# A change to a kernel

A Trainium2 kernel in raw Bass. Each change is traced through the code before it is run; then its result is given, and at the end why.

## The inputs

The reference program's inputs, by name, type and shape:

~~~text
x: float32 [16, 112, 256]
ctx_1024: float32 [16, 375, 256]
L0_xattn_Wq: float32 [256, 256]
L0_xattn_bq: float32 [256]
L0_xattn_Wk: float32 [256, 256]
L0_xattn_bk: float32 [256]
L0_xattn_Wv: float32 [256, 256]
L0_xattn_bv: float32 [256]
L0_xattn_Wo: float32 [256, 256]
L0_xattn_bo: float32 [256]
L0_ffn_classifier_weight: float32 [40, 256]
L0_ffn_e_score_correction_bias: float32 [40]
L0_ffn_gate_up_proj: float32 [40, 256, 256]
L0_ffn_down_proj: float32 [32, 256, 128]
L1_xattn_Wq: float32 [256, 256]
L1_xattn_bq: float32 [256]
L1_xattn_Wk: float32 [256, 256]
L1_xattn_bk: float32 [256]
L1_xattn_Wv: float32 [256, 256]
L1_xattn_bv: float32 [256]
L1_xattn_Wp: float32 [256, 256]
L1_xattn_bp: float32 [256]
L1_ffn_w_gate: float32 [704, 256]
L1_ffn_w_up: float32 [704, 256]
L1_ffn_w_down: float32 [256, 704]
~~~

## The kernel

This version passes the check below. Parts that the changes do not touch are left out, as marked.

~~~python
import numpy as np
import concourse.bass as bass
from concourse import mybir
from contextlib import ExitStack
F32 = mybir.dt.float32
F16 = mybir.dt.float16
U32 = mybir.dt.uint32
ALU = mybir.AluOpType
ACT = mybir.ActivationFunctionType
AX_X = mybir.AxisListType.X
B, S, D = 16, 112, 256
M = 375
KC = 125
NJ = M // KC
H, HD = 16, 16
C2 = D // 128
PAIRS = H // 2
GT, GI = 4, 4
ER, EZ, TOPK, EI = 32, 8, 6, 128
ET = ER + EZ
# ... lines 21 to 23 left out
CT = CB * S
FI = 704
FCH = [128] * 5 + [64]
# ... lines 27 to 32 stand in the diff
NW16 = 3 * 6 * D // 16 // B
EPS = 1e-5
PRED = 1.0 - 2.0 ** -22
# ... lines 36 to 42 left out
class Chain:
    def __init__(self, eng, sem):
        self.eng, self.sem, self.base, self.i, self.per, self.k = eng, sem, 0, None, 0, 0
# ... lines 46 to 51 left out
    def link(self, ins):
        ins.then_inc(self.sem, 1)
        self.k += 1
        if self.i is None:
            self.base += 1
            self.k = 0
            self.eng.wait_ge(self.sem, self.base)
        else:
            self.eng.wait_ge(self.sem, self.i * self.per + (self.base + self.k))
class Tally:
# ... lines 62 to 66 left out
    def step(self, n=1):
        self.eng.reg_add(self.reg, self.reg, n)
def build(nc, x, ctxT, attn, wc, ebias, powers, wgu, wdn, fg, fu, fd, out):
    ctx = ExitStack()
    with ctx:
        def sb(name, shape, dt=F32):
            return ctx.enter_context(nc.sbuf_tensor(name, shape, dt))
        def sem(name):
            return ctx.enter_context(nc.semaphore(name))
        kscr = nc.dram_tensor("kscr", (B, C2, 128, 2, M), F16, kind="Internal").ap()
        qscr = nc.dram_tensor("qscr", (B, C2, 128, 2, S), F16, kind="Internal").ap()
        X = sb("X", [S, B * D])
        ident = sb("ident", [128, 128])
        ident16 = sb("ident16", [128, 128], F16)
        wq = [sb(f"wq{l}", [128, C2, D]) for l in (0, 1)]
# ... lines 82 to 84 left out
        bqk = [sb(f"bqk{l}", [128, 2 * C2]) for l in (0, 1)]
        bv_sb = [sb(f"bv{l}", [128, C2]) for l in (0, 1)]
        bo_sb = [sb(f"bo{l}", [128, D]) for l in (0, 1)]
        ctx_sb = [sb(f"ctx{p}", [128, C2, M]) for p in (0, 1)]
# ... lines 89 to 91 left out
        mv = sb("mv", [128, 2 * B])
        var, nt, rstd = (sb(n, [128, B]) for n in ("var", "nt", "rstd"))
        xn = [sb(f"xn{p}", [128, D]) for p in (0, 1)]
        xT = [sb(f"xT{p}", [128, C2, S]) for p in (0, 1)]
        ksp = [sb(f"ksp{p}", [128, C2, 2, M], F16) for p in (0, 1)]
        qsp = [sb(f"qsp{p}", [128, C2, 2, S], F16) for p in (0, 1)]
        Kp = sb("Kp", [128, NR * PAIRS * M], F16)
        Qz = sb("Qz", [128, NR * PAIRS * 2 * S], F16)
# ... lines 100 to 109 left out
        xT2 = sb("xT2", [128, C2, B * S])
        wc_sb = sb("wc_sb", [128, C2, ET])
        eb_sb = sb("eb_sb", [128, ET])
        W = sb("W", [128, B * ET])
# ... lines 114 to 130 left out
        spare = Pr[0][:, :, :, :].rearrange("r j h q -> r (j h q)")
        probs, biased, gt, eq, cu, c2 = (spare[0:S, B * ET * n:B * ET * (n + 1)].rearrange("q (b e) -> q b e", e=ET)
                                         for n in range(6))
        spare1 = Pr[1][:, :, :, :].rearrange("r j h q -> r (j h q)")
        hfirst, hrest = ([spare1[:, CT * (2 * n + p):CT * (2 * n + p + 1)] for p in (0, 1)] for n in (0, 1))
        sg, hf, qh = (spare1[:, FI * n:FI * (n + 1)] for n in range(3))
        xq = spare1[:, 3 * FI:3 * FI + D]
        xqT = spare1[:, 3 * FI + D:3 * FI + D + C2 * S].rearrange("p (c q) -> p c q", c=C2)
        hT = spare1[:, 3 * FI + D + C2 * S:3 * FI + D + (C2 + 6) * S].rearrange("p (c q) -> p c q", c=6)
        kfull = [spare1[:, CH * CT + C2 * M * n:CH * CT + C2 * M * (n + 1)].rearrange("p (c m) -> p c m", c=C2)
                 for n in (0, 1)]
        at = 3 * FI + D + (C2 + 6) * S
        qrh, qch = (spare1[:, at + FI * n:at + FI * (n + 1)] for n in range(2))
        at += 2 * FI
# ... lines 145 to 150 stand in the diff
        LG0, LGW = 2 * 512, 64
        first_weights_loaded = sem("first_weights_loaded")
        x_loaded = sem("x_loaded")
# ... lines 154 to 162 left out
        x_normalised = sem("x_normalised")
        x_is_turned = sem("x_is_turned")
        xT_copied = sem("xT_copied")
        keys_projected = sem("keys_projected")
        queries_projected = sem("queries_projected")
        keys_high_ready = sem("keys_high_ready")
        keys_low_ready = sem("keys_low_ready")
        queries_high_ready = sem("queries_high_ready")
        queries_low_ready = sem("queries_low_ready")
        split_stored = [sem(f"split_stored{p}") for p in (0, 1)]
        kq_loaded = [sem(f"kq_loaded{r}") for r in range(NR)]
        values_ctx_loaded = [sem(f"values_ctx_loaded{p}") for p in (0, 1)]
# ... lines 175 to 182 left out
        col_scores_ready = sem("col_scores_ready")
# ... lines 184 to 186 left out
        out_projected = sem("out_projected")
        residual_added = sem("residual_added")
        sums_copied = sem("sums_copied")
# ... lines 190 to 195 stand in the diff
        logits_ready = sem("logits_ready")
        logits_shifted = sem("logits_shifted")
        tokens_routed = sem("tokens_routed")
# ... lines 199 to 245 left out
        def qslot(s):
            return (0, 1, 0)[s]
# ... lines 248 to 252 left out
        def _(sp):
            for par in (0, 1):
                sp.sem_inc(split_stored[par], 16)
            def load_ctx(b, par):
                sp.dma_start(ctx_sb[par][:, :, :].rearrange("p c m -> p (c m)"),
                             ctxT[bass.ds(b, 1)].rearrange("b p n -> p (b n)")).then_inc(ctx_loaded[par], 16)
            def weight(dst, src, done):
                sp.dma_start(dst[:, :, :], src.rearrange("(c p) o -> p c o", p=128)).then_inc(done, 16)
# ... lines 261 to 264 left out
            sp.dma_start(bqk[0][:, :], attn[0]["bqk"]).then_inc(first_weights_loaded, 16)
            load_ctx(1, 1)
            for l in (0, 1):
                a = attn[l]
                if l == 1:
                    weight(wq[1], a["wq"], weights_loaded)
                    weight(wk[1], a["wk"], weights_loaded)
                    sp.dma_start(bqk[1][:, :], a["bqk"]).then_inc(weights_loaded, 16)
# ... lines 273 to 285 left out
            def store_keys(b, n, par):
                for ready in (keys_high_ready, keys_low_ready):
                    sp.wait_ge(ready, n)
                sp.dma_start(kscr[bass.ds(b, 1)].rearrange("b c p s m -> p (b c) (s m)"),
                             ksp[par][:, :, :, :].rearrange("p c s m -> p c (s m)")).then_inc(split_stored[par], 16)
            def store_queries(b, n, par):
                for ready in (queries_high_ready, queries_low_ready):
                    sp.wait_ge(ready, n)
                sp.dma_start(qscr[bass.ds(b, 1)].rearrange("b c p s m -> p (b c) (s m)"),
                             qsp[par][:, :, :, :].rearrange("p c s m -> p c (s m)")).then_inc(split_stored[par], 16)
            for l in (0, 1):
# ... lines 297 to 313 stand in the diff
                    for part in (0, 1):
# ... lines 315 to 324 stand in the diff
                    load_ctx(2, 0)
                    with sp.Fori(0, B // 2 - 2) as i:
                        for par in (0, 1):
                            sp.wait_ge(keys_projected, i * 2 + (par + 3))
                            load_ctx(i * 2 + (par + 3), 1 - par)
                            store_keys(i * 2 + par, i * 2 + (par + 2), par)
                            store_queries(i * 2 + par, i * 2 + (par + 2), par)
                    sp.wait_ge(keys_projected, B - 1)
                    load_ctx(B - 1, 1)
                    sp.wait_ge(padding_set, 7)
                    for b in range(B - 4, B):
                        store_keys(b, b + 2, b % 2)
# ... lines 337 to 353 stand in the diff
                        sp.wait_ge(values_projected, 2 * (B * l + b + 1))
                        load_values_ctx(b + 2, b % 2)
# ... lines 356 to 362 stand in the diff
                        sp.dma_start(wgu_sb[e % NE][:, :, :], wgu[e].rearrange("(c p) o -> p c o", p=128)).then_inc(
                            gate_up_weights_loaded[e % NE], 16)
                        sp.dma_start(wdn_sb[e % NE][:, :], wdn[e]).then_inc(down_weights_loaded[e % NE], 16)
# ... lines 366 to 370 left out
                    sp.wait_ge(keys_projected, B + 2)
                    load_ctx(2, 0)
                    with sp.Fori(0, B // 2 - 2) as i:
                        for par in (0, 1):
                            sp.wait_ge(keys_projected, i * 2 + (B + par + 3))
                            load_ctx(i * 2 + (par + 3), 1 - par)
                            store_keys(i * 2 + par, i * 2 + (B + par + 2), par)
                    sp.wait_ge(keys_projected, 2 * B - 1)
# ... lines 379 to 384 stand in the diff
            with sp.Fori(0, B) as i:
                sp.wait_ge(ffn_added, i + 1)
# ... lines 387 to 389 left out
        def _(pool):
            nc.gpsimd.memset(onecol[:, :], 1.0).then_inc(constants_set, 1)
            nc.gpsimd.memset(warm[:, :], 0.0).then_inc(constants_set, 1)
            nc.gpsimd.memset(ident[:, :], 0.0).then_inc(ident_ready, 1)
# ... lines 394 to 400 left out
            nc.gpsimd.memset(Qz[:, :], 0.0).then_inc(padding_set, 1)
# ... lines 402 to 404 left out
            nc.gpsimd.memset(fq[64:128, 5 * D:6 * D], 0.0).then_inc(padding_set, 1)
            nc.gpsimd.memset(fq[64:128, 11 * D:12 * D], 0.0).then_inc(padding_set, 1)
# ... lines 407 to 413 stand in the diff
            pool.wait_ge(weights_loaded, NW)
            add_bias(0)
            def quantise_weights(b):
# ... lines 417 to 423 left out
                P.tensor_tensor(blocks(qrw), blocks(w0), spread(rcw[b % 2]), ALU.mult).then_inc(pool_link, 1)
                pool.wait_ge(pool_link, 7 * b + 1)
                P.tensor_tensor(qcw, qrw, qrw, ALU.mult).then_inc(pool_link, 1)
                pool.wait_ge(pool_link, 7 * b + 2)
                P.tensor_scalar(qtw, qcw, 4.0, 1.0, ALU.is_ge, ALU.add)
                P.tensor_scalar(qcw, qcw, 16.0, 1.0, ALU.is_ge, ALU.add).then_inc(pool_link, 1)
                pool.wait_ge(pool_link, 7 * b + 3)
                P.tensor_tensor(qcw, qcw, qtw, ALU.mult).then_inc(pool_link, 1)
                pool.wait_ge(pool_link, 7 * b + 4)
                P.tensor_scalar(qrw, qrw, PRED, None, ALU.mult)
                P.tensor_scalar(qcw, qcw, MAGIC, None, ALU.mult).then_inc(pool_link, 1)
                pool.wait_ge(pool_link, 7 * b + 5)
                P.tensor_tensor(qrw, qrw, qcw, ALU.add).then_inc(pool_link, 1)
                pool.wait_ge(pool_link, 7 * b + 6)
                P.tensor_tensor(qrw, qrw, qcw, ALU.subtract).then_inc(pool_link, 1)
                pool.wait_ge(pool_link, 7 * b + 7)
                P.tensor_tensor(blocks(w0), blocks(qrw), spread(scw[b % 2]), ALU.mult).then_inc(weights_quantised, 1)
            for b in range(B):
                quantise_weights(b)
            with pool.Fori(0, B // 2) as i:
                for par in (0, 1):
                    pool.wait_ge(keys_high_ready, i * 2 + (B + par + 2))
                    nc.gpsimd.tensor_tensor(ksp[par][:, :, 1, :], kfull[par], ksp[par][:, :, 0, :],
                                            ALU.subtract).then_inc(keys_low_ready, 1)
            add_bias(1)
            G = nc.gpsimd
            def over(dst, src, factor, nb, done):
                blk = lambda t: t[0:S, 0:16 * nb].rearrange("p (b e) -> p b e", e=16)
                G.tensor_tensor(blk(dst), blk(src), factor[0:S, :].rearrange("p (b o) -> p b o", o=1).broadcast_to(
                    [S, nb, 16]), ALU.mult).then_inc(done, 1)
# ... lines 454 to 489 left out
        def _(pe):
            mm = nc.tensor.matmul
            pe.wait_ge(ident_ready, 4)
            pe.sem_inc(keys_projected, 1)
# ... lines 494 to 496 left out
            def project_keys(l, g, par, nctx):
                pe.wait_ge(ctx_loaded[par], nctx)
                wait_from(pe, keys_low_ready if l == 0 else keys_high_ready, g)
# ... lines 500 to 503 left out
                last.then_inc(keys_projected, 1)
            for l in (0, 1):
                g0 = B * l
# ... lines 507 to 510 left out
                def turn_x(g, par):
                    pe.wait_ge(x_normalised, g + 1)
                    for c in range(C2):
                        last = nc.tensor.transpose(ps[:, 6 + par, c * S:(c + 1) * S],
                                                   xn[par][0:S, 128 * c:128 * c + 128], ident[0:S, 0:S])
                    last.then_inc(x_is_turned, 1)
                def project_queries(g, par):
                    pe.wait_ge(xT_copied, g + 1)
                    if not (isinstance(g, int) and g == 0):
                        pe.wait_ge(queries_low_ready, g)
                    for m in range(C2):
                        for c in range(C2):
                            last = mm(ps[:, 4 + par, m * S:(m + 1) * S], wq[l][:, c, 128 * m:128 * m + 128],
                                      xT[par][:, c, :], start=(c == 0), stop=(c == C2 - 1))
# ... lines 525 to 551 stand in the diff
                    if p == 1 and g > 0:
                        pe.wait_ge(maxima_copied, g)
                    k0, q0 = (g % NR * PAIRS + p) * M, (g % NR * PAIRS + p) * 2 * S
                    for u in (0, 1):
                        last = mm(ps[0:S, 2 * (p % 2) + u, 0:M], Qz[0:96, q0 + u * S:q0 + (u + 1) * S],
                                  Kp[0:96, k0:k0 + M], start=True, stop=True)
                    last.then_inc(row_scores_ready, 1)
                def score_cols(g, k):
                    t, j = divmod(k, NJ)
                    if k == 0:
                        pe.wait_ge(maxima_flattened, 32 * (g + 1))
                    if g * NJ * GT + k >= 2:
                        pe.wait_ge(exps_ready, g * NJ * GT + k - 1)
                    for u in (0, 1):
                        p = 2 * t + u
                        k0, q0 = (g % NR * PAIRS + p) * M + j * KC, (g % NR * PAIRS + p) * 2 * S
                        last = mm(ps[0:KC, 4 + k % 2, u * 2 * S:(u + 1) * 2 * S],
                                  Kp[0:98, k0:k0 + KC], Qz[0:98, q0:q0 + 2 * S], start=True, stop=True)
                    last.then_inc(col_scores_ready, 1)
                def sum_values(g, t):
# ... lines 572 to 575 left out
                    for j in range(NJ):
                        pe.wait_ge(exps_ready, g * NJ * GT + NJ * t + j + 1)
# ... lines 578 to 604 left out
                def project_values(g, j, c):
                    if j == 0 and c == 0:
                        pe.wait_ge(values_ctx_loaded[g % 2], 16 * (B // 2 * l + (g - g0) // 2 + 1))
# ... lines 608 to 610 left out
                    last = mm(ps[0:KC, 7, (j % 2) * D:(j % 2 + 1) * D],
                              ctx_sb[g % 2][:, c, j * KC:(j + 1) * KC], wv[l][:, c, :],
# ... lines 613 to 615 left out
                def project_out(g):
                    pe.wait_ge(values_biased, g + 1)
                    for c in range(C2):
# ... lines 619 to 636 stand in the diff
                        elif step == "M" and b < B - 1:
                            turn_maxima(g + 1)
                        elif step == "C":
                            score_cols(g, next(cols))
                        elif step == "A":
                            sum_values(g, next(sums))
                        elif step == "S" and b > 0:
                            turn_sums(g - 1)
                        elif step == "T" and b > 0:
# ... lines 646 to 653 left out
                if l == 0:
# ... lines 655 to 687 left out
                    mm(ps[0:1, 2, 0:ER], onecol[0:S, :], used[0:S, :], start=True, stop=True).then_inc(used_by_chunks, 1)
# ... lines 689 to 697 left out
                    def gate_up(e, c, bank, done):
# ... lines 699 to 703 left out
                        last.then_inc(done, 1)
                    def down(e, h, bank, done):
# ... lines 706 to 708 left out
                        last.then_inc(done, 1)
# ... lines 710 to 730 left out
                    pe.wait_ge(keys_high_ready, 2 * B + 1)
# ... lines 732 to 762 left out
            def gate_or_up(w, bank, done):
# ... lines 764 to 768 left out
                last.then_inc(done, 1)
# ... lines 770 to 807 left out
        def _(act):
            A = nc.scalar.activation
            def keys_high(l, g, i, par):
                act.wait_ge(keys_projected, g + 2)
                act.wait_ge(split_stored[par], i * (32 - 16 * l) + (32 * (B // 2 * l) + 16))
                if l == 1:
                    act.wait_ge(keys_low_ready, g)
                    for m in range(C2):
                        A(kfull[par][:, m, :], ps[:, 4 + 2 * par + m, 0:M], ACT.Identity, bias=bqk[1][:, 2 + m:3 + m])
                for m in range(C2):
                    last = A(ksp[par][:, m, 0, :], ps[:, 4 * l + 2 * par + m, 0:M], ACT.Identity,
                             bias=bqk[l][:, 2 + m:3 + m])
                last.then_inc(keys_high_ready, 1)
            for l in (0, 1):
                g0 = B * l
# ... lines 823 to 825 left out
                    act.wait_ge(experts_done, 1)
                def x_turned(g, par):
                    act.wait_ge(x_is_turned, g + 2)
# ... lines 829 to 859 stand in the diff
                    act.wait_ge(col_scores_ready, g * NJ * GT + k + 1)
                    A(Pr[g % 2][0:KC, j, GI * t:GI * t + GI, :].rearrange("r h q -> r (h q)"),
                      ps[0:KC, 4 + k % 2, 0:GI * S], ACT.Exp, scale=scale).then_inc(exps_ready, 1)
                def values_out(g):
                    act.wait_ge(values_projected, 2 * g + 1)
                    A(Vx[g % 2][0:KC, 0:2, :, 0:HD],
                      ps[0:KC, 7, :].rearrange("r (j h d) -> r j h d", j=2, d=HD), ACT.Copy).then_inc(values_copied, 1)
                def last_values_out(g):
                    act.wait_ge(values_projected, 2 * g + 2)
                    A(Vx[g % 2][0:KC, 2, :, 0:HD], ps[0:KC, 7, 0:D].rearrange("r (h d) -> r h d", d=HD),
                      ACT.Copy).then_inc(values_copied, 1)
# ... lines 871 to 875 left out
                def sums_out(g):
                    act.wait_ge(values_summed, g + 1)
                    A(Ot[:, :, :].rearrange("r t q -> r (t q)"), ps[:, 6, 0:GT * S], ACT.Copy).then_inc(sums_copied, 1)
# ... lines 879 to 894 left out
                if l == 0:
# ... lines 896 to 898 left out
                    with act.Fori(0, B // 2) as i:
                        for par in (0, 1):
# ... lines 901 to 903 left out
                            A(xT[par][:, :, :].rearrange("p c q -> p (c q)"), ps[:, par, 0:C2 * S], ACT.Copy).then_inc(router_xT_copied, 1)
# ... lines 905 to 908 left out
                    A(probs, probs, ACT.Exp).then_inc(router_exps_ready, 1)
# ... lines 910 to 917 left out
                    A(warm[:, :], warm[:, :], ACT.Silu).then_inc(silu_table_loaded, 1)
                    act.wait_ge(silu_table_loaded, 1)
                    def first_silu(e):
                        if e < ER:
                            act.wait_ge(first_gate_up_ready, e + 1)
                            A(hfirst[e % 2], ps[:, e % 2, 0:CT], ACT.Silu).then_inc(first_silu_ready, 1)
                    def rest_silu(c):
                        rest_n.step()
                        act.wait_ge(rest_gate_up_ready, rest_n.now())
                        A(hrest[c % 2], ps[:, 2 + c % 2, 0:CT], ACT.Silu).then_inc(rest_silu_ready, 1)
# ... lines 928 to 933 left out
            for k, (w, pieces) in enumerate(TURNS):
                act.wait_ge(weights_turned, k + 1)
                a, c, _ = pieces[0]
                if w < 2:
                    n = sum(FCH[a] for a, _, _ in pieces)
                    A((fgT, fuT)[w][:, c, 128 * a:128 * a + n], ps[:, k % 2, 0:n], ACT.Copy).then_inc(weights_copied, 1)
                else:
                    n, r = len(pieces) // 2, FCH[c]
                    A(fdT[0:r, c:c + n, :], ps[0:r, k % 2, 0:256 * n].rearrange("r (c o) -> r c o", o=D),
                      ACT.Copy).then_inc(weights_copied, 1)
            def xq_turned(i):
                act.wait_ge(xq_is_turned, i + 1)
                A(xqT[:, :, :].rearrange("p c q -> p (c q)"), ps[:, 4, 0:C2 * S], ACT.Copy).then_inc(xqT_copied, 1)
            def gate(i):
                act.wait_ge(ffn_gate_ready, i + 1)
                A(sg[0:S, :].rearrange("p (a b) -> p a b", a=2), ps[0:S, 0:2, 0:FI // 2], ACT.Silu).then_inc(ffn_silu_ready, 1)
            def h_turned(i):
                act.wait_ge(hq_is_turned, i + 1)
                A(hT[:, 0:3, :].rearrange("p c q -> p (c q)"), ps[:, 5, 0:3 * S], ACT.Copy).then_inc(hqT_copied, 1)
                A(hT[:, 3:5, :].rearrange("p c q -> p (c q)"), ps[:, 6, 0:2 * S], ACT.Copy).then_inc(hqT_copied, 1)
                A(hT[0:64, 5, :], ps[0:64, 6, 2 * S:3 * S], ACT.Copy).then_inc(hqT_copied, 1)
# ... lines 955 to 967 left out
        def _(dve):
            V = nc.vector
# ... lines 970 to 992 stand in the diff
            def scale_weights(b, k):
                w0 = fq[:, 16 * NW16 * b:16 * NW16 * (b + 1)]
                if k == 0:
                    ch.link(V.tensor_reduce(amw[:, :], w0.rearrange("p (b e) -> p b e", e=16), AX_X, ALU.max,
                                            apply_absolute_value=True))
                elif k == 1:
                    if b >= 2:
                        dve.wait_ge(weights_quantised, b - 1)
                    ch.link(V.tensor_scalar(scw[b % 2][:, :], amw[:, :], 1.0 / 6.0, 1e-12, ALU.mult, ALU.max))
                else:
                    V.reciprocal(rcw[b % 2][:, :], scw[b % 2][:, :]).then_inc(weight_scales_ready, 1)
            def fp4_step(p, r, c, n, k):
                if k == 0:
                    return V.tensor_scalar(c[0:p, 0:n].bitcast(U32), r[0:p, 0:n].bitcast(U32), 0x7F800000, None,
                                           ALU.bitwise_and)
                if k == 1:
                    return V.tensor_scalar(c[0:p, 0:n], c[0:p, 0:n], 1.0, MAGIC, ALU.max, ALU.mult)
                if k == 2:
                    return V.scalar_tensor_tensor(r[0:p, 0:n], r[0:p, 0:n], PRED, c[0:p, 0:n], ALU.mult, ALU.add)
                return V.tensor_tensor(r[0:p, 0:n], r[0:p, 0:n], c[0:p, 0:n], ALU.subtract)
# ... lines 1013 to 1049 stand in the diff
                    dve.wait_ge(row_scores_ready, g * PAIRS + p + 1)
                    V.tensor_reduce(ext[0:S, 2 * p:2 * p + 2], ps[0:S, 2 * (p % 2):2 * (p % 2) + 2, 0:M],
                                    AX_X, red).then_inc(row_maximum_taken, 1)
                def split_maxima(g):
                    dve.wait_ge(row_maximum_taken, (g + 1) * PAIRS)
                    ch.link(V.tensor_scalar(mm16[0:S, 0:H], ext[0:S, :], -1.0, None, ALU.mult))
                    V.scalar_tensor_tensor(mm16[0:S, H:2 * H], ext[0:S, :], -1.0, mm16[0:S, 0:H],
                                           ALU.mult, ALU.subtract).then_inc(maxima_split, 1)
                def copy_maxima(g):
                    dve.wait_ge(maxima_turned, g + 1)
                    if g > 0:
                        dve.wait_ge(maxima_flattened, 32 * g)
                    V.tensor_copy(mT[0:2 * H, :], ps[0:2 * H, 3, 400:400 + S // 2].bitcast(F16)).then_inc(maxima_copied, 1)
                def normalise(g):
# ... lines 1064 to 1066 left out
                    V.tensor_tensor(Oq[0:S, :].rearrange("q (h d) -> q h d", d=HD), sums[:, :, 0:HD],
                                    den[0:S, :].rearrange("q (h o) -> q h o", o=1).broadcast_to([S, H, HD]),
                                    ALU.mult).then_inc(values_normalised, 1)
                def residual(g, b):
# ... lines 1071 to 1073 left out
                    V.tensor_tensor(xb, xb, ps[0:S, 7, 0:D], ALU.add).then_inc(residual_added, 1)
                    dve.wait_ge(residual_added, g + 1)
                    V.bn_stats(stats[0:S, b * 6:b * 6 + 6], xb).then_inc(stats_ready, 1)
# ... lines 1077 to 1086 stand in the diff
                        if step == "max" and b < B - 1:
                            row_maximum(g + 1, next(pairs))
                        elif step == "split" and b < B - 1:
                            split_maxima(g + 1)
                        elif step == "copy" and b < B - 1:
                            copy_maxima(g + 1)
                        elif step == "normalise" and b > 0:
# ... lines 1094 to 1100 left out
                dve.wait_ge(stats_ready, g0 + B)
                if l == 0:
                    norms(True)
                    with dve.Fori(0, B // 2) as i:
                        for par in (0, 1):
                            dve.wait_ge(router_x_turned, i * 2 + (par + 1))
                            layer_norm(i * 2 + par, xn[par]).then_inc(router_x_normalised, 1)
# ... lines 1108 to 1111 left out
                    V.tensor_tensor(probs, lg, spread(top[0:S, :]), ALU.subtract).then_inc(logits_shifted, 1)
# ... lines 1113 to 1125 left out
                    src, step = eq, 1
                    while step < ET:
# ... lines 1128 to 1130 left out
                        src, step = dst, 2 * step
# ... lines 1132 to 1136 left out
                    V.scalar_tensor_tensor(w3, probs, ESCALE, gt, ALU.mult, ALU.mult).then_inc(tokens_routed, 1)
# ... lines 1138 to 1152 left out
                    def gate(h, bank, done):
                        V.tensor_tensor(h, h, ps[:, bank, CT:2 * CT], ALU.mult).then_inc(done, 1)
                    def add(e, c, bank, done):
# ... lines 1156 to 1160 left out
                        last.then_inc(done, 1)
# ... lines 1162 to 1214 left out
            def x_scales(i, par):
                ch.link(layer_norm(i, xn[0]))
                scales(S, xn[0], amx, scx[par], rcx, NX).then_inc(x_scales_ready, 1)
# ... lines 1218 to 1220 left out
            def gate_h(i, par):
                dve.wait_ge(ffn_silu_ready, i + 1)
                dve.wait_ge(ffn_up_ready, i + 1)
                V.tensor_tensor(hf[0:S, :].rearrange("p (a b) -> p a b", a=2),
                                sg[0:S, :].rearrange("p (a b) -> p a b", a=2), ps[0:S, 2:4, 0:FI // 2],
                                ALU.mult).then_inc(h_gated, 1)
# ... lines 1227 to 1260 left out
def kernel(**inputs):
# ... lines 1262 to 1265 left out
    def give(name, a):
        a = np.ascontiguousarray(a)
        arrays[name] = a
        return nc.dram_tensor(name, a.shape, mybir.dt.from_np(a.dtype), kind="ExternalInput").ap()
# ... lines 1270 to 1273 left out
    for l, wo in ((0, "o"), (1, "p")):
        p = f"L{l}_xattn_"
        bias = np.stack([g[p + "bq"][:128], g[p + "bq"][128:], g[p + "bk"][:128], g[p + "bk"][128:]], axis=1)
# ... lines 1277 to 1290 left out
~~~

## The check

Each version is built for the chip and then run in the instruction-level simulator with its race detector on. The run must end, and the outputs must be finite and agree with the reference within bounds. A version can fail by a data race, a semaphore race, a deadlock, NaN or inf, wrong values, a read of memory that it has not written, or a refusal by the build. The simulator fills memory that was never written with NaN and refuses most reads of bytes that still belong to an earlier tile.

## Change 1, to the kernel above

~~~diff
--- before.py
+++ after.py
@@ -27,6 +27,10 @@
 NR = 4
 NE = 4
 PE_FIRST = "R R V V R V V R W R W R R R M"
+PE_FRONT = "turn project turn project turn R R project R R turn R R project R R M V V V V W W"
+DVE_FRONT = "low norm norm norm low max max max max low max max max max split low copy"
+QG = 4
+NG = B // QG
 PE_ORDER = "R R V C C V R C V C R V C R S C R C W C W R C R C T A A C C M O A A"
 DVE_ORDER = "max q max q max q max max max normalise max max split copy residual"
 ACT_ORDER = "exp exp exp exp values exp exp exp exp last exp exp turned exp exp sums"
@@ -145,6 +149,10 @@
         qrx, qcx = (spare1[:, at + D * n:at + D * (n + 1)] for n in range(2))
         fgT, fuT = (spare[:, C2 * FI * n:C2 * FI * (n + 1)].rearrange("p (c o) -> p c o", c=C2) for n in (0, 1))
         fdT = spare[:, 2 * C2 * FI:2 * C2 * FI + 6 * D].rearrange("p (c o) -> p c o", c=6)
+        xns = [spare[:, D * b:D * (b + 1)] for b in range(B)]
+        xTs = [spare1[:, C2 * QG * S * g:C2 * QG * S * (g + 1)].rearrange("p (c n) -> p c n", c=C2) for g in range(NG)]
+        qsps = xT2[:, :, :].rearrange("p c n -> p (c n)").bitcast(F16).rearrange(
+            "p (g b c s q) -> p g b c s q", g=NG, b=QG, c=C2, s=2)
         qrw, qcw, qtw = (xT2[:, 0, 16 * NW16 * n:16 * NW16 * (n + 1)] for n in range(3))
         ps = ctx.enter_context(nc.psum_tensor("ps", [128, 8, 512], F32))
         psf = ps[:, :, :].rearrange("p k n -> p (k n)")
@@ -190,6 +198,15 @@
         sums_turned = sem("sums_turned")
         values_normalised = sem("values_normalised")
         values_are_turned = sem("values_are_turned")
+        group_normalised = sem("group_normalised")
+        group_turned = sem("group_turned")
+        group_xT_copied = sem("group_xT_copied")
+        group_projected = sem("group_projected")
+        group_high_ready = sem("group_high_ready")
+        group_low_ready = sem("group_low_ready")
+        group_stored = sem("group_stored")
+        first_queries_loaded = sem("first_queries_loaded")
+        group_queries_loaded = sem("group_queries_loaded")
         router_x_normalised = sem("router_x_normalised")
         router_x_turned = sem("router_x_turned")
         router_xT_copied = sem("router_xT_copied")
@@ -297,17 +314,23 @@
                 def load_values_ctx(b, par):
                     sp.dma_start(ctx_sb[par][:, :, :].rearrange("p c m -> p (c m)"), ctxT[b]).then_inc(
                         values_ctx_loaded[par], 16)
-                def load_kq(b):
-                    k0, q0 = b % NR * PAIRS * M, b % NR * PAIRS * 2 * S
+                def load_keys(b):
+                    k0 = b % NR * PAIRS * M
                     for s in range(3):
                         kd = kscr[b, :, :, kslot(s)].rearrange("c (p r) m -> r (c p) m", r=32)
                         sp.dma_start(Kp[32 * s:32 * s + 32, k0:k0 + PAIRS * M].rearrange(
                             "r (p m) -> r p m", p=PAIRS), kd).then_inc(kq_loaded[b % NR], 16)
+                def load_queries(b0, nb, done):
+                    q0 = b0 % NR * PAIRS * 2 * S
+                    for s in range(3):
                         for a in (0, 1):
-                            qd = qscr[b, :, :, qslot(s)].rearrange("c (p a r) m -> a r (c p) m", a=2, r=HD)[a]
+                            qd = qscr[b0:b0 + nb, :, :, qslot(s)].rearrange("b c (p a r) m -> a r (b c p) m", a=2, r=HD)[a]
                             r0 = 32 * s + HD * a
-                            sp.dma_start(Qz[r0:r0 + HD, q0:q0 + PAIRS * 2 * S].rearrange(
-                                "r (p a q) -> r p a q", p=PAIRS, a=2)[:, :, a, :], qd).then_inc(kq_loaded[b % NR], 16)
+                            sp.dma_start(Qz[r0:r0 + HD, q0:q0 + nb * PAIRS * 2 * S].rearrange(
+                                "r (p a q) -> r p a q", p=nb * PAIRS, a=2)[:, :, a, :], qd).then_inc(done, 16)
+                def load_kq(b):
+                    load_keys(b)
+                    load_queries(b, 1, kq_loaded[b % NR])
                 def flatten(b):
                     sp.wait_ge(maxima_copied, B * l + b + 1)
                     q0 = b % NR * PAIRS * 2 * S
@@ -315,10 +338,9 @@
                         sp.dma_start(Qz[96 + part:97 + part, q0:q0 + PAIRS * 2 * S].rearrange("o (h q) -> o h q", q=S),
                                      mT[H * part:H * part + H, :]).then_inc(maxima_flattened, 16)
                 def load_first(b):
-                    sp.wait_ge(split_stored[b], (32 if l == 0 else 32 * (B // 2) + 16 * (B // 2) + 16) + 16)
+                    sp.wait_ge(split_stored[b], 32 + 16)
                     load_kq(b)
-                    if l == 0:
-                        sp.wait_ge(keys_projected, B + b)
+                    sp.wait_ge(keys_projected, B + b)
                     load_values_ctx(b, b)
                 if l == 0:
                     sp.wait_ge(keys_projected, 2)
@@ -337,17 +359,20 @@
                         store_queries(b, b + 2, b % 2)
                         if b in (B - 3, B - 2):
                             load_first(b - (B - 3))
+                    for par in (0, 1):
+                        sp.wait_ge(split_stored[par], 32 * (B // 2) + 16)
+                    load_kq(2)
                 else:
-                    with sp.Fori(0, B // 2 - 2) as i:
-                        for par in (0, 1):
-                            store_queries(i * 2 + par, i * 2 + (B + par + 2), par)
-                    for b in range(B - 4, B):
-                        store_queries(b, B + b + 2, b % 2)
-                        if b in (B - 3, B - 2):
-                            load_first(b - (B - 3))
-                for par in (0, 1):
-                    sp.wait_ge(split_stored[par], 32 * (B // 2) * (l + 1) + 16)
-                load_kq(2)
+                    for g in range(NG):
+                        sp.wait_ge(group_high_ready, g + 1)
+                        sp.wait_ge(group_low_ready, g + 1)
+                        sp.dma_start(qscr[QG * g:QG * (g + 1)].rearrange("b c p s m -> p (b c) (s m)"),
+                                     qsps[:, g].rearrange("p b c s q -> p (b c) (s q)")).then_inc(group_stored, 16)
+                        if g == 0:
+                            sp.wait_ge(group_stored, 16)
+                            load_queries(0, 1, first_queries_loaded)
+                        elif g == 1:
+                            load_queries(1, QG - 1, group_queries_loaded)
                 flatten(0)
                 for b in range(B - 1):
                     if b + 2 < B:
@@ -356,7 +381,10 @@
                     if b + 3 < B:
                         if b > 0:
                             sp.wait_ge(col_scores_ready, NJ * GT * (B * l + b))
-                        load_kq(b + 3)
+                        if l == 1 and b == 1:
+                            sp.wait_ge(group_stored, 16 * NG)
+                        if l == 0 or b > 0:
+                            load_kq(b + 3)
                     flatten(b + 1)
                 if l == 0:
                     def load_expert(e):
@@ -379,6 +407,15 @@
                     load_ctx(B - 1, 1)
                     for b in range(B - 4, B):
                         store_keys(b, B + b + 2, b % 2)
+                    for par in (0, 1):
+                        sp.wait_ge(split_stored[par], 48 * (B // 2) + 16)
+                    sp.wait_ge(col_scores_ready, NJ * GT * B)
+                    for b in range(NR):
+                        load_keys(b)
+                    sp.wait_ge(keys_projected, 2 * B)
+                    for b in (0, 1):
+                        sp.dma_start(ctx_sb[b][:, :, :].rearrange("p c m -> p (c m)"), ctxT[b]).then_inc(
+                            values_ctx_loaded[b], 16)
                     for e in range(NE, ER):
                         sp.wait_ge(first_gate_up_ready, e - NE + 3)
                         load_expert(e)
@@ -407,7 +444,7 @@
             pool.wait_ge(padding_set, 6)
             nc.gpsimd.memset(fq[:, 12 * D + 2 * FI:18 * D], 0.0).then_inc(padding_set, 1)
             def add_bias(l):
-                pool.wait_ge(x_normalised, B * l + B)
+                pool.wait_ge(group_normalised if l else x_normalised, B)
                 with pool.Fori(0, B) as i:
                     xb = X[:, bass.ds(i * D, D)]
                     nc.gpsimd.tensor_tensor(xb, xb, bo_sb[l][0:S, :], ALU.add).then_inc(bias_added, 1)
@@ -525,27 +562,43 @@
                     last.then_inc(queries_projected, 1)
                 if l == 0:
                     project_keys(0, 0, 0, 16)
-                turn_x(g0, 0)
-                turn_x(g0 + 1, 1)
-                project_queries(g0, 0)
-                with pe.Fori(0, B // 2 - 1) as i:
-                    for k in (1, 2):
-                        g = i * 2 + (g0 + k)
-                        if l == 0:
+                    turn_x(0, 0)
+                    turn_x(1, 1)
+                    project_queries(0, 0)
+                    with pe.Fori(0, B // 2 - 1) as i:
+                        for k in (1, 2):
+                            g = i * 2 + k
                             project_keys(0, g, k % 2, i * 16 + (16 + 16 * (k // 2)))
-                        turn_x(g + 1, 1 - k % 2)
-                        project_queries(g, k % 2)
-                if l == 0:
+                            turn_x(g + 1, 1 - k % 2)
+                            project_queries(g, k % 2)
                     project_keys(0, B - 1, 1, 8 * B)
-                project_queries(g0 + B - 1, 1)
-                if l == 0:
+                    project_queries(B - 1, 1)
                     pe.wait_ge(weights_loaded, NW)
                     pe.wait_ge(constants_set, 2)
                     pe.wait_ge(padding_set, 7)
-                pe.wait_ge(queries_low_ready, g0 + B + 1)
-                pe.wait_ge(keys_low_ready, g0 + B + 1)
-                pe.wait_ge(keys_high_ready, g0 + B + 1)
-                pe.wait_ge(queries_high_ready, g0 + B + 1)
+                    pe.wait_ge(queries_low_ready, B + 1)
+                    pe.wait_ge(keys_low_ready, B + 1)
+                    pe.wait_ge(keys_high_ready, B + 1)
+                    pe.wait_ge(queries_high_ready, B + 1)
+                def turn_group(q):
+                    pe.wait_ge(group_normalised, QG * (q + 1))
+                    if q >= 2:
+                        pe.wait_ge(group_xT_copied, q)
+                    for c in range(C2):
+                        for k in range(QG):
+                            last = nc.tensor.transpose(ps[:, (4 if q else 0) + c, k * S:(k + 1) * S],
+                                                       xns[QG * q + k][0:S, 128 * c:128 * c + 128], ident[0:S, 0:S])
+                    last.then_inc(group_turned, 1)
+                def project_group(q):
+                    pe.wait_ge(group_xT_copied, q + 1)
+                    if q >= 2:
+                        pe.wait_ge(group_high_ready, q)
+                        pe.wait_ge(group_low_ready, q)
+                    for m in range(C2):
+                        for c in range(C2):
+                            last = mm(ps[:, (6 if q else 2) + m, 0:QG * S], wq[1][:, c, 128 * m:128 * m + 128],
+                                      xTs[q][:, c, :], start=(c == 0), stop=(c == C2 - 1))
+                    last.then_inc(group_projected, 1)
                 def score_rows(g, p):
                     if g * PAIRS + p >= 2:
                         pe.wait_ge(row_maximum_taken, g * PAIRS + p - 1)
@@ -619,18 +672,31 @@
                         last = mm(ps[0:S, 7, 0:D], On[:, c, :], wo[l][:, c, :], start=(c == 0), stop=(c == C2 - 1))
                     last.then_inc(out_projected, 1)
                 def keys_here(b):
-                    pe.wait_ge(kq_loaded[b % NR], 9 * 16 * (B // NR * l + b // NR + 1))
-                keys_here(0)
+                    pe.wait_ge(kq_loaded[b % NR], 16 * (9 * (b // NR + 1) if l == 0 else 9 * (B // NR + b // NR) + 3))
+                    if l == 1 and b < NR:
+                        pe.wait_ge(group_queries_loaded if b else first_queries_loaded, 16 * 6)
+                if l == 0:
+                    keys_here(0)
                 for b in range(-1, B):
                     g = g0 + b
                     if 0 <= b < B - 1:
                         keys_here(b + 1)
                     rows, cols, sums = iter(range(PAIRS)), iter(range(NJ * GT)), iter(range(GT))
                     values = iter([(j, c) for j in range(NJ) for c in range(C2)])
-                    for step in (PE_FIRST if b < 0 else PE_ORDER).split():
-                        if step == "R" and b < B - 1:
-                            score_rows(g + 1, next(rows))
+                    turns, projects = iter(range(NG)), iter(range(NG))
+                    for step in ((PE_FRONT if l else PE_FIRST) if b < 0 else PE_ORDER).split():
+                        if step == "turn":
+                            turn_group(next(turns))
+                        elif step == "project":
+                            project_group(next(projects))
+                        elif step == "R" and b < B - 1:
+                            p = next(rows)
+                            if l == 1 and b < 0 and p == 0:
+                                keys_here(0)
+                            score_rows(g + 1, p)
                         elif step in ("V", "W") and b < B - 1:
+                            if l == 1 and b < 0:
+                                pe.wait_ge(group_low_ready, NG)
                             project_values(g + 1, *next(values))
                             if step == "W":
                                 values_begun = g + 2
@@ -829,31 +895,36 @@
                     A(xT[par][:, :, :].rearrange("p c q -> p (c q)"), ps[:, 6 + par, 0:C2 * S], ACT.Identity).then_inc(xT_copied, 1)
                 def queries_high(g, i, par):
                     act.wait_ge(queries_projected, g + 1)
-                    if l == 1:
-                        act.wait_ge(split_stored[par], i * 16 + (32 * (B // 2) + 16 * (B // 2) + 16))
                     for m in range(C2):
                         last = A(qsp[par][:, m, 0, :], ps[:, 4 + par, m * S:(m + 1) * S], ACT.Identity,
                                  bias=bqk[l][:, m:m + 1])
                     last.then_inc(queries_high_ready, 1)
                 if l == 0:
                     keys_high(0, 0, 0, 0)
-                x_turned(g0, 0)
-                x_turned(g0 + 1, 1)
-                queries_high(g0, 0, 0)
-                with act.Fori(0, B // 2 - 1) as i:
-                    for k in (1, 2):
-                        g = i * 2 + (g0 + k)
-                        if l == 0:
+                    x_turned(0, 0)
+                    x_turned(1, 1)
+                    queries_high(0, 0, 0)
+                    with act.Fori(0, B // 2 - 1) as i:
+                        for k in (1, 2):
+                            g = i * 2 + k
                             keys_high(0, g, i + k // 2, k % 2)
-                        x_turned(g + 1, 1 - k % 2)
-                        queries_high(g, i + k // 2, k % 2)
-                if l == 0:
+                            x_turned(g + 1, 1 - k % 2)
+                            queries_high(g, i + k // 2, k % 2)
                     keys_high(0, B - 1, B // 2 - 1, 1)
-                queries_high(g0 + B - 1, B // 2 - 1, 1)
-                if l == 0:
+                    queries_high(B - 1, B // 2 - 1, 1)
                     act.wait_ge(weights_loaded, NW)
                     act.wait_ge(padding_set, 7)
                     act.wait_ge(constants_set, 2)
+                else:
+                    for q in range(NG):
+                        act.wait_ge(group_turned, q + 1)
+                        t = 4 if q else 0
+                        A(xTs[q], ps[:, t:t + 2, 0:QG * S], ACT.Copy).then_inc(group_xT_copied, 1)
+                        act.wait_ge(group_projected, q + 1)
+                        for m in range(C2):
+                            last = A(qsps[:, q, :, m, 0, :], ps[:, (6 if q else 2) + m, 0:QG * S].rearrange(
+                                "p (b q) -> p b q", q=S), ACT.Identity, bias=bqk[1][:, m:m + 1])
+                        last.then_inc(group_high_ready, 1)
                 scale = 0.25 if l == 0 else -0.25
                 def exps(g, k):
                     t, j = divmod(k, NJ)
@@ -970,23 +1041,23 @@
             ch = Chain(dve, dve_link)
             def hold():
                 V.memset(junk[:, :], 0.0)
-            def norms(have_stats):
+            def norms(have_stats, b0=0, b1=B):
                 if not have_stats:
-                    for b in range(B):
+                    for b in range(b0, b1):
                         last = V.bn_stats(stats[0:S, 6 * b:6 * b + 6], X[:, b * D:(b + 1) * D])
                     ch.link(last)
-                for b in range(B):
+                for b in range(b0, b1):
                     last = V.bn_aggr(mv[0:S, 2 * b:2 * b + 2], stats[0:S, 6 * b:6 * b + 6])
                 ch.link(last)
-                mva = mv[0:S, :].rearrange("p (b e) -> p b e", e=2)
-                ch.link(V.tensor_scalar(var[0:S, :], mva[:, :, 1], EPS, None, ALU.add))
-                ch.link(V.tensor_scalar(nt[0:S, :].bitcast(U32), var[0:S, :].bitcast(U32), 1, None, ALU.logical_shift_right))
-                ch.link(V.tensor_scalar(rstd[0:S, :].bitcast(U32), nt[0:S, :].bitcast(U32), -1.0, float(0x5F3759DF),
-                                        ALU.mult, ALU.add))
+                mva = mv[0:S, 2 * b0:2 * b1].rearrange("p (b e) -> p b e", e=2)
+                v, h, r = (a[0:S, b0:b1] for a in (var, nt, rstd))
+                ch.link(V.tensor_scalar(v, mva[:, :, 1], EPS, None, ALU.add))
+                ch.link(V.tensor_scalar(h.bitcast(U32), v.bitcast(U32), 1, None, ALU.logical_shift_right))
+                ch.link(V.tensor_scalar(r.bitcast(U32), h.bitcast(U32), -1.0, float(0x5F3759DF), ALU.mult, ALU.add))
                 for _ in range(3):
-                    ch.link(V.scalar_tensor_tensor(nt[0:S, :], rstd[0:S, :], -0.5, rstd[0:S, :], ALU.mult, ALU.mult))
-                    ch.link(V.tensor_tensor(nt[0:S, :], nt[0:S, :], var[0:S, :], ALU.mult))
-                    ch.link(V.scalar_tensor_tensor(rstd[0:S, :], nt[0:S, :], 1.5, rstd[0:S, :], ALU.add, ALU.mult))
+                    ch.link(V.scalar_tensor_tensor(h, r, -0.5, r, ALU.mult, ALU.mult))
+                    ch.link(V.tensor_tensor(h, h, v, ALU.mult))
+                    ch.link(V.scalar_tensor_tensor(r, h, 1.5, r, ALU.add, ALU.mult))
             def layer_norm(b, dst):
                 return V.tensor_scalar(dst[0:S, :], X[:, bass.ds(b * D, D)], mv[0:S, bass.ds(b * 2, 1)],
                                        rstd[0:S, bass.ds(b, 1)], ALU.subtract, ALU.mult)
@@ -1013,37 +1084,44 @@
             dve.wait_ge(x_loaded, 16)
             for l in (0, 1):
                 g0 = B * l
-                norms(False)
+                norms(False, 0, B if l == 0 else QG)
                 def split_low(g, par):
-                    if l == 0:
-                        dve.wait_ge(keys_high_ready, g + 2)
-                        for m in range(C2):
-                            last = V.scalar_tensor_tensor(ksp[par][:, m, 1, :], ps[:, 2 * par + m, 0:M],
-                                                          bqk[l][:, 2 + m:3 + m], ksp[par][:, m, 0, :],
-                                                          ALU.add, ALU.subtract)
-                        last.then_inc(keys_low_ready, 1)
+                    dve.wait_ge(keys_high_ready, g + 2)
+                    for m in range(C2):
+                        last = V.scalar_tensor_tensor(ksp[par][:, m, 1, :], ps[:, 2 * par + m, 0:M],
+                                                      bqk[l][:, 2 + m:3 + m], ksp[par][:, m, 0, :],
+                                                      ALU.add, ALU.subtract)
+                    last.then_inc(keys_low_ready, 1)
                     dve.wait_ge(queries_high_ready, g + 2)
                     for m in range(C2):
                         last = V.scalar_tensor_tensor(qsp[par][:, m, 1, :], ps[:, 4 + par, m * S:(m + 1) * S],
                                                       bqk[l][:, m:m + 1], qsp[par][:, m, 0, :], ALU.add, ALU.subtract)
                     last.then_inc(queries_low_ready, 1)
-                for b in (0, 1):
-                    layer_norm(b, xn[b]).then_inc(x_normalised, 1)
-                dve.wait_ge(x_is_turned, g0 + 2)
-                layer_norm(2, xn[0]).then_inc(x_normalised, 1)
+                def norm_group(q):
+                    for b in range(QG * q, QG * (q + 1)):
+                        layer_norm(b, xns[b]).then_inc(group_normalised, 1)
+                def low_group(q):
+                    dve.wait_ge(group_high_ready, q + 1)
+                    for m in range(C2):
+                        last = V.scalar_tensor_tensor(qsps[:, q, :, m, 1, :], ps[:, (6 if q else 2) + m, 0:QG * S].rearrange(
+                            "p (b q) -> p b q", q=S), bqk[1][:, m:m + 1], qsps[:, q, :, m, 0, :], ALU.add, ALU.subtract)
+                    last.then_inc(group_low_ready, 1)
                 if l == 0:
+                    for b in (0, 1):
+                        layer_norm(b, xn[b]).then_inc(x_normalised, 1)
+                    dve.wait_ge(x_is_turned, g0 + 2)
+                    layer_norm(2, xn[0]).then_inc(x_normalised, 1)
                     dve.wait_ge(first_weights_loaded, NW0)
-                with dve.Fori(0, B // 2 - 2) as i:
-                    for par in (0, 1):
-                        g = i * 2 + (g0 + par)
-                        dve.wait_ge(x_is_turned, g + 3)
-                        layer_norm(i * 2 + (par + 3), xn[1 - par]).then_inc(x_normalised, 1)
-                        split_low(g, par)
-                dve.wait_ge(x_is_turned, g0 + B - 1)
-                layer_norm(B - 1, xn[1]).then_inc(x_normalised, 1)
-                for b in range(B - 4, B):
-                    split_low(g0 + b, b % 2)
-                if l == 0:
+                    with dve.Fori(0, B // 2 - 2) as i:
+                        for par in (0, 1):
+                            g = i * 2 + (g0 + par)
+                            dve.wait_ge(x_is_turned, g + 3)
+                            layer_norm(i * 2 + (par + 3), xn[1 - par]).then_inc(x_normalised, 1)
+                            split_low(g, par)
+                    dve.wait_ge(x_is_turned, g0 + B - 1)
+                    layer_norm(B - 1, xn[1]).then_inc(x_normalised, 1)
+                    for b in range(B - 4, B):
+                        split_low(g0 + b, b % 2)
                     dve.wait_ge(weights_loaded, NW)
                 red = ALU.max if l == 0 else ALU.min
                 def row_maximum(g, p):
@@ -1077,10 +1155,26 @@
                 if l == 0:
                     dve.wait_ge(ffn_weights_loaded, 16 * 5)
                     dve.wait_ge(padding_set, 7)
-                for p in range(PAIRS):
-                    row_maximum(g0, p)
-                split_maxima(g0)
-                copy_maxima(g0)
+                if l == 0:
+                    for p in range(PAIRS):
+                        row_maximum(g0, p)
+                    split_maxima(g0)
+                    copy_maxima(g0)
+                else:
+                    norm_group(0)
+                    norms(False, QG, B)
+                    norm, low, pairs = iter(range(1, NG)), iter(range(NG)), iter(range(PAIRS))
+                    for step in DVE_FRONT.split():
+                        if step == "norm":
+                            norm_group(next(norm))
+                        elif step == "low":
+                            low_group(next(low))
+                        elif step == "max":
+                            row_maximum(g0, next(pairs))
+                        elif step == "split":
+                            split_maxima(g0)
+                        elif step == "copy":
+                            copy_maxima(g0)
                 for b in range(B):
                     g, pairs, steps = g0 + b, iter(range(PAIRS)), iter(range(3))
                     for step in DVE_ORDER.split():
~~~

### Trace

1. Hunks in diff order.
 - Constants `PE_FRONT`, `DVE_FRONT`, `QG=4`, `NG=4`.
 - Views: `xns` over `spare` (Pr[0]), `xTs` over `spare1` (Pr[1]), `qsps` over `xT2` as F16.
 - Nine semaphores.
 - SP: `load_kq` split into `load_keys` and `load_queries`; `load_first` for layer 0 only; layer 1 stores queries by group; `load_kq(3)` skipped in layer 1; layer 1 keys and first contexts loaded ahead of experts `NE` and up.
 - Pool: `add_bias(1)` waits on `group_normalised`.
 - PE: `turn_group` (banks 0,1, then 4,5), `project_group` (2,3, then 6,7), new `keys_here` counts.
 - ACT: group copies and high halves.
 - DVE: `norms` over a range, `norm_group`, `low_group`, interleaved maxima.

2. Sizes. `xns` ends at 16*256 = 4096 floats and `xTs` at 2*4*112*4 = 3584. Pr's visible indexing (NJ, H, S) gives 3*16*112 = 5376 per row, so both fit. `xT2` holds 2*1792 = 3584 floats = 7168 F16; `qsps` needs 4*4*2*2*112 = 7168, exact. Group projections are 448 columns wide, inside the 512-float bank that the Trainium skill's PSUM page allows one matmul. The two `m` outputs have a bank each, so their `start` flags do not meet. In `load_queries`, p, c and b have steps 32*2*S, 128*2*S and 256*2*S, so `(b c p)` merges; the destination has 8*nb pairs and ends at row 96. Nothing is misshapen.

3. Does `kq_loaded` still count right? Layer 0 posts nine DMAs per batch, 36 per slot. Layer 1's `load_keys` posts three: for b=0 the wait is 16*(9*4+3) = 16*39, met. For b=4, `load_kq` adds nine, 48; the wait is 9*5+3 = 48. For b=12, 9*7+3 = 66 = 36+3+27. Queries for b=0 use `first_queries_loaded` at 96 (six DMAs), and b=1..3 `group_queries_loaded` at 96 (six DMAs of three batches). Consistent.

4. Early key load. `sp.wait_ge(split_stored[par], 48 * (B // 2) + 16)` is 400 = 16 + 8*32 + 8*16, all layer 1 key stores landed. `col_scores_ready` at `NJ*GT*B` = 192 means layer 0 has finished with Kp. Suspicion: `keys_projected, 2 * B` covers key 30 only, since key g brings the count to g+2 and key 31 needs 33; can `ctx_sb[1]` be overwritten while key 31 is projected? `store_keys(15, ...)` waits for both ready semaphores at 33, which follow ACT's `keys_projected, g + 2` = 33, and SP reached that before this load. The 2B wait is redundant rather than short.

5. Could SP's new waits deadlock the experts? Before, SP already waited for all the keys to be split before `load_expert(NE)`; now it also waits for their DMAs and for finished layer 0 scores. Neither needs an expert from NE on. `values_ctx_loaded` gets one increment per parity there, matching 16*(8+0+1) = 144 for batches 16 and 17.

6. Removed PE wait `keys_low_ready, g0 + B + 1` for layer 1. Pool reads `kfull` in `spare1`, and `xTs` may overlap it (CH's line is left out). What orders Pool's last subtraction before ACT's write of `xTs`? SP's last `store_keys` waits for `keys_low_ready` 33; only then does SP issue experts 4 and up; their weights gate the later experts, and ACT waits `experts_done, 1` entering layer 1. The same chain covers `qrw` and its neighbours in `xT2`, quantised earlier on Pool, and the experts' readers of `xT2`. The exact increment of `experts_done` is left out; its name and the wait are what print.

7. Layer 1 front, traced for a stall. DVE: norms 0..3, group 0, norms 4..15, then low0. PE turn0 (`group_normalised` 4), project0 (`group_xT_copied` 1), ACT high0, DVE low0, norm1..3. PE turn1 (8), project1, turn2 (12, xT copy 2). Then `keys_here(0)`: SP stores group 0 after high 1 and low 1, waits `group_stored` 16, loads six; R0 and R1 proceed. project2 waits high 2, low 2: DVE's second `low` precedes any max. R2 needs max0, available. turn3; R4 and R5 need max2 and max3, whose R2 and R3 precede. project3 needs low2, which follows max3 and high2; satisfied. R6, R7, M after `split`; low3 has its high after project3. Then `copy`, and V waits `group_low_ready, NG`. SP's `flatten(0)` follows group 3's store, which needs low3, before `copy`. The counts agree: 8 R, 4 V plus 2 W, 4 each of turn, project and low, 8 max, 3 norm. No cycle.

8. PSUM conflicts. R0 overwrites banks 0,1 after ACT copied turn0, since PE waited for xT copy 1. R1 overwrites 2,3 after low0: the loaded queries come from a store that waited for `group_low_ready` 1. turn2 overwrites 4,5 after xT copy 2; turn3 after 3. project2 and project3 overwrite 6,7 after high and low. V uses bank 7 after low3. score_cols uses 4,5 after xT copy 4, waited on in project3. M's bank 3 use follows the eight maxima through `maxima_split`. For each group DVE's low waits for ACT's high, so two readers do not meet on one bank. At entry, the DVE normalisation that turn0 awaits is queued after the expert work, and PE waits `keys_high_ready, 2 * B + 1` for banks 4..7.

9. SBUF reuse. ACT's exps for batch 16 write Pr[0] over `xns`: ACT has waited `group_turned` 4, after the last PE read. Batch 17 writes Pr[1] over `xTs` after `group_projected` 4. `xTs[0]` covers `hfirst`, read by PE's expert matmuls before `experts_done`. DVE writes `xns` over router scratch after its own use; lines between router and experts are partly left out.

10. DRAM and Qz. Layer 1 group stores overwrite qscr after layer 0's last loads: PE waited for those and SP waited on col scores 192. `load_queries(1, 3, ...)` reads only group 0, landed at 16. `load_kq(4)` is behind `group_stored` 64 and col scores NJ*GT*17, so slot 0 is free. `load_kq(3)` is rightly skipped. No intermediate value of `group_stored` is ambiguous: the wait for 16 is met while only group 0's store is issued.

11. Values and operands. `norms(b0, b1)` slices mv, var, nt and rstd alike; each link waits for the previous result, so `norm_group(0)` reads finished rstd[0:4], and the second call touches columns 4..15. `add_bias(1)` waits for 16 normalisations, after every X read of the front, and residual follows. `low_group` has one PSUM tensor input and one SBUF, legal on VectorE by the Trainium skill's PSUM page. `xns`, `xTs` and `qsps` are each written before reading: DVE for normalised rows, ACT for the transpose and high half, DVE for the low half, both stored only after their waits.

12. Weighing: every suspicion closed. The riskiest new access is ACT's `xTs` write over `kfull` after the removed Pool wait; it is closed by SP's `sp.wait_ge(ready, n)` before the expert loads and by `act.wait_ge(experts_done, 1)`. What remains is risk in left-out lines. The forecast is that the version passes.

Verdict before the run: it passes the check (chance of passing: 85 in 100).

### Result

The version passed the check. It also gave the right result on a Trainium2 chip.

## Why change 1 passed

A near version failed with a semaphore race:

~~~text
SemaphoreRace: SP (I-594) increments semaphore 154:first_queries_loaded from 96 to 112 and is not ordered after PE (I-7397)'s wait for it >= 96, which can be met by SP (I-585) (incremented it to 16), SP (I-586) (incremented it to 32), SP (I-587) (incremented it to 48), SP (I-588) (incremented it to 64), SP (I-589) (incremented it to 80), SP (I-590) (incremented it to 96) and also by SP (I-586) (incremented it to 32), SP (I-587) (incremented it to 48), SP (I-588) (incremented it to 64), SP (I-589) (incremented it to 80), SP (I-590) (incremented it to 96) and this update: on hardware the wait may pass after either.
~~~

From that version to this one:

~~~diff
--- before.py
+++ after.py
@@ -207,4 +207,5 @@
         group_stored = sem("group_stored")
         first_queries_loaded = sem("first_queries_loaded")
+        group_queries_loaded = sem("group_queries_loaded")
         router_x_normalised = sem("router_x_normalised")
         router_x_turned = sem("router_x_turned")
@@ -372,5 +373,5 @@
                             load_queries(0, 1, first_queries_loaded)
                         elif g == 1:
-                            load_queries(1, QG - 1, first_queries_loaded)
+                            load_queries(1, QG - 1, group_queries_loaded)
                 flatten(0)
                 for b in range(B - 1):
@@ -674,5 +675,5 @@
                     pe.wait_ge(kq_loaded[b % NR], 16 * (9 * (b // NR + 1) if l == 0 else 9 * (B // NR + b // NR) + 3))
                     if l == 1 and b < NR:
-                        pe.wait_ge(first_queries_loaded, 16 * (6 if b == 0 else 12))
+                        pe.wait_ge(group_queries_loaded if b else first_queries_loaded, 16 * 6)
                 if l == 0:
                     keys_here(0)
~~~

The easiest break is the wait before the first score matmul of layer 1. SP runs `load_queries(0, 1, first_queries_loaded)`, six DMAs, then stores group 1 and issues six more. Nothing orders that second batch after PE's wait or after the first six DMAs have landed: group 1's store needs only `group_high_ready` and `group_low_ready` at 2, which follow `project_group(1)`, and PE does that before `keys_here(0)`.

In the near version both batches raised `first_queries_loaded`, and PE waited for 96. The message says the wait may be met by I-585 to I-590, or by I-586 to I-590 plus I-594, likely the first DMA of `load_queries(1, QG - 1, ...)`. Rows of `Qz` for batch 0 could then still be missing when PE reads.

Here `load_queries(1, QG - 1, group_queries_loaded)` has its own semaphore, and `keys_here` waits for 16*6 on the one that fits the batch. Each then has exactly six increments, so 96 means all six landed.

The rule comes from the message, and the skill's DMA page supports it: DMAs in flight that share a semaphore can fill each other's count. `group_stored` escapes this because its wait for 16 stands before group 1's store is issued.

The trace in hindsight. The forecast was right. Step 3 decided it: six DMAs on each of the two query semaphores, 6*16 = 96, and `kq_loaded` at 39, 48 and 66 increments, all of which recount. It did not ask what a shared semaphore would allow; step 10 put that question to `group_stored` alone, so the near fault is closed by the counts without being named.



Step 6 rests on the left-out increment of `experts_done`, and step 9 on left-out router lines and on `CT`, whose `CB` is not printed. The result settles those doubts for the simulator; the chip run shows a right result, not an ordering.

To carry over. When one load is split into batches that can be in flight together, check that a wait for the first batch's full count cannot be filled by the next batch: give each its own semaphore, or issue the second only after that wait or after the first batch has landed.
